# A change to a kernel

A Trainium2 kernel in raw Bass. Each change is traced through the code before it is run; then its result is given, and at the end why.

## The inputs

The reference program's inputs, by name, type and shape:

~~~text
x: float32 [1250, 1024]
src: int32 [21250]
dst: int32 [21250]
edge_weight: float32 [21250]
L0_gnn_bias: float32 [1024]
L0_ffn_router_w: float32 [8, 1024]
L0_ffn_w1: float32 [8, 512, 1024]
L0_ffn_b1: float32 [8, 512]
L0_ffn_w2: float32 [8, 1024, 512]
L0_ffn_b2: float32 [8, 1024]
~~~

## The kernel

This version passes the check below. Parts that the changes do not touch are left out, as marked.

~~~python
from contextlib import ExitStack
import concourse.bass as bass
from concourse import mybir
ALU = mybir.AluOpType
ACT = mybir.ActivationFunctionType
AX = mybir.AxisListType
F32 = mybir.dt.float32
F16 = mybir.dt.float16
I32 = mybir.dt.int32
U32 = mybir.dt.uint32
P = 128
N = 1250
D = 1024
KB = D // P
NE = 21250
E = 8
F = 512
FB = F // P
HALF = 512
EPS = 1e-5
SCALE = 64.0
TILES = (N + P - 1) // P
LAST = N - P
REPEAT = P * TILES - N
WIN = 64
WINS = D // WIN
GRP = 4
LEAST = 3
CHUNKS = (NE + P - 1) // P
NCH = 172
FAR = 2 ** 20
BIG = 512.0
CAP = N // P * P + 2 * P
DUMP = E * CAP
TILES_MAX = (2 * N + E * (P - 1)) // P
TMAX = 32
UNITS = 8
RING = UNITS // 2
MAGIC = 0x5F3759DF
H_ID, H_TRI, H_ONE, H_IOTA, H_END = 0, 128, 256, 384, 384 + D
S_ID, S_I64, S_I16, S_I8, S_CH, S_EB, S_MASK, S_DUMP, S_IT, S_SC, S_END = (
    0, 128, 192, 208, 216, 220, 228, 238, 258, 290, 291)
class Chain:
    def __init__(self, eng, sem, per):
        self.eng, self.sem, self.per, self.base, self.n = eng, sem, per, 0, 0
    def start(self, index):
        assert self.n in (0, self.per), (self.n, self.per)
        self.base, self.n = index * self.per, 0
    def inc(self, ins):
        self.n += 1
        ins.then_inc(self.sem, 1)
    def link(self, ins):
        self.inc(ins)
        self.eng.wait_ge(self.sem, self.base + self.n)
    def link_apart(self, ins, passed):
        self.link(ins)
        self.eng.sem_inc(passed, 1)
def build_program(nc, x, src, dst, edge_w, bias, router, w1u, w2u, b1, b2, c16, c32, ci, cl, out):
    ctx = ExitStack()
    with ctx:
        def sb(name, shape, dt):
            return ctx.enter_context(nc.sbuf_tensor(name, shape, dt))
        def sem(name):
            return ctx.enter_context(nc.semaphore(name))
        lists = nc.dram_tensor("lists", [DUMP + 4 * P, 4], I32).ap()
        rows = nc.dram_tensor("rows", [N, D], I32).ap()
        acc = nc.dram_tensor("acc", [N + P, D], F32).ap()
        k16 = sb("k16", [P, H_END], F16)
        k32 = sb("k32", [P, S_END], F32)
# ... lines 70 to 104 left out
        hT = xTs[:, 0]
        edge_i = xln2[:, 0:4 * P].bitcast(I32).rearrange("p (h j e) -> p h j e", h=2, j=2)
        edge_f = xln2[:, 4 * P:6 * P].rearrange("p (h e) -> p h e", h=2)
        tmp_i = xln2[:, 6 * P:8 * P].bitcast(I32).rearrange("p (h e) -> p h e", h=2)
        behind = slots[:, 0].rearrange("p a b c -> p (a b c)")[:, NCH * WIN:].bitcast(F32)
        eT = behind[:, 0:8 * P].rearrange("p (q n) -> p q n", q=4)
# ... lines 111 to 116 left out
        wrow = sb("wrow", [1, 6, WINS], F32)
        wtab = sb("wtab", [1, 5, WINS], I32)
        wpack = sb("wpack", [1, 2, WINS], I32)
        wlow = row2[:, 1, :].bitcast(F32)
        whigh = xb[:, 1, :]
# ... lines 122 to 128 left out
        logit = sb("logit", [P, 2, E], F32)
        m8 = sb("m8", [P, 8], F32)
        i8 = sb("i8", [P, 8], U32)
        idf = sb("idf", [P, 2], F32)
        nb = sb("nb", [P, 1], F32)
        ex = sb("ex", [P, 1], F32)
        gs = sb("gs", [P, 1], F32)
        ent = sb("ent", [P, 2, 2, 4], I32)
        pick = sb("pick", [P, 2, E], F32)
        mk = sb("mk", [P, 2, E], F16)
        mcum = sb("mcum", [P, 2, E], F16)
        pos = sb("pos", [P, 3, E], F32)
        slotf = sb("slotf", [P, 2], F32)
        slot_i = sb("slot_i", [P, 2, 2], I32)
        cnts = sb("cnts", [1, 6, E], F32)
        cnti = sb("cnti", [1, 4, E], I32)
        tf = sb("tf", [1, 6, TMAX], F32)
        ftab = sb("ftab", [1, 2, TMAX], I32)
        fmisc = sb("fmisc", [1, 3, E], I32)
        ents = sb("ents", [P, 8, 4], I32)
        gidx = sb("gidx", [P, 1], I32)
        dest_i = sb("dest_i", [P, 1], I32)
        psA = ctx.enter_context(nc.psum_tensor("psA", [P, 2, HALF], F32))
        psT = ctx.enter_context(nc.psum_tensor("psT", [P, 2, KB, P], F16))
        psW = ctx.enter_context(nc.psum_tensor("psW", [P, 4, HALF], F32))
        psG = (psA[:].rearrange("p a n -> p (a n)"), psW[:, 2:4, :].rearrange("p a n -> p (a n)"))
        psR = psW[:, 0]
        psK = psW[:, 1]
        psH = psW[:, 2]
        psHT = psW[:, 3].bitcast(F16).rearrange("p (s f n) -> p s f n", s=2, f=FB)
        s = {}
        for name in """k32_in consts_in edges_in biases_in ffn_bias_in bcast_in pads_set quant_done edges_turned
                       parts_done dst1h_done wtab_done range_turned range_done range_row stat_hi_done stat_lo_done
                       win_merged dve_passed pool_passed act_passed sp_passed brought wsplit_done xln_done hi1_done lo1_done xb_done t1_done t1_copied
                       gnn_done x1_done stats_done xln2_done hi2_done lo2_done t2_done t2_copied router_done
                       nb_done exp_done gate_done mask_done rank_done slot_done count_done table_done rws_done
                       lists_set mcum_zero wsplit_hi gidx_done
                       lo_done hi_done ents_in xs_in xs_done l1_done hsum_done gelu_done hhi_done hlo_done ht_done ht_copied l2_done
                       ysum_done y_done dest_done y_added out_done
                       xsT_copied c_edge c_rng c_ln c_rt c_rk c_tab c_row""".split():
            s[name] = sem(name)
        S = s
        src1h_ready = [sem(f"src1h_ready{g}") for g in range(GRP)]
        src1h_used = [sem(f"src1h_used{g}") for g in range(GRP)]
        x_in = [sem(f"x_in{h}") for h in range(2)]
        x1_out = [sem(f"x1_out{h}") for h in range(2)]
        row_out = [sem(f"row_out{h}") for h in range(2)]
        listed = [sem(f"listed{h}") for h in range(2)]
        unit_in = [sem(f"unit_in{r}") for r in range(UNITS)]
        ident = k16[:, H_ID:H_ID + P]
        tri = k16[:, H_TRI:H_TRI + P]
# ... lines 180 to 182 left out
        ident32 = k32[:, S_ID:S_ID + P]
        def tile_start(t):
            return P * t - REPEAT * (t // (TILES - 1))
        def tiles(body, eng):
            body(0, 0)
            body(1, 1)
            with eng.Fori(1, TILES // 2 - 1) as i:
                body(2 * i, 0)
                body(2 * i + 1, 1)
            for t in range(TILES - 2, TILES + 2):
                body(t, t % 2)
        def within(v, low, high):
            return v if isinstance(v, int) else v.with_bounds(min_val=low, max_val=high)
        def known(t, low):
            return t >= low if isinstance(t, int) else True
        def below(t, high):
            return t < high if isinstance(t, int) else True
        def stats_for(eng, w, stat_group):
            both = eng.value_load(wpack[0:1, 1, bass.ds(w, 1)], min_val=0, max_val=2 ** 12)
            begin, end = within(both >> 6, 0, NCH // GRP), within(both & 63, 0, NCH // GRP)
            with eng.If(end > begin):
                with eng.Fori(begin, end) as g:
                    stat_group(within(g, 0, NCH // GRP - 1))
        def experts_of(eng, i):
            v = eng.value_load(ftab[0:1, 0, bass.ds(i, 1)], min_val=0, max_val=127)
            return within(v & 7, 0, E - 1), within(v >> 4, 0, E - 1), (v & 8) > 0
        def window_range(eng, w):
            v = eng.value_load(wpack[0:1, 0, bass.ds(w, 1)], min_val=2, max_val=2 ** 24)
            return (within((v >> 6) & 255, 0, NCH - LEAST * GRP), within(v & 63, LEAST, NCH // GRP),
                    within(v >> 14, 0, WINS * NCH // GRP))
        block = ctx.enter_context(nc.Block())
        @block.sync
        def _(sp):
# ... lines 216 to 237 left out
            def load_x(t):
                sp.wait_ge(S["xb_done"], t - 1)
                sp.wait_ge(S["xln_done"], t - 1)
                sp.dma_start(xin[:, t % 2, :], x[bass.ds(tile_start(t), P), :]).then_inc(x_in[t % 2], 16)
            def load_unit(e, u, place):
                w = w1u if u < 4 else w2u
                sp.dma_start(staging[:, place, :], w[bass.ds(4 * e + u % 4, 1), :, :].rearrange("a p n -> (a p) n")
                             ).then_inc(unit_in[place], 16)
            def load_bias(e):
                if not (isinstance(e, int) and e == 0):
                    sp.wait_ge(S["ffn_bias_in"], 32 * e)
                    sp.sem_inc(S["sp_passed"], 1)
                place = ffn_bias[:, bass.ds(e & 3, 1), :].rearrange("p a n -> p (a n)")
                sp.dma_start(place[:, 0:F], b1[bass.ds(e, 1), :].to_broadcast([P, F])).then_inc(S["ffn_bias_in"], 16)
                sp.dma_start(place[:, F:F + D], b2[bass.ds(e, 1), :].to_broadcast([P, D])
                             ).then_inc(S["ffn_bias_in"], 16)
            load_x(2)
            for t in range(TILES + 1):
# ... lines 256 to 265 left out
                if u >= 0:
                    sp.wait_ge(S["x1_done"], u + 1)
                    sp.dma_start(acc[bass.ds(tile_start(u), P), :], x1[:, u % 2, :]).then_inc(x1_out[u % 2], 16)
                if t + 3 < TILES:
                    load_x(t + 3)
                if t in (2, 3):
                    load_bias(t - 2)
                if u >= 0:
                    sp.wait_ge(S["lo2_done"], u + 1)
                    sp.dma_start(rows[bass.ds(tile_start(u), P), :], row2[:, u % 2, :].bitcast(I32)
                                 ).then_inc(row_out[u % 2], 16)
            sp.wait_ge(S["t2_done"], TILES)
            for h in range(2):
                sp.wait_ge(row_out[h], 16 * (TILES // 2))
            sp.wait_ge(S["xs_in"], 16)
            for u in range(RING, UNITS):
                load_unit(1, u, u)
            with sp.Fori(2, E) as e:
                for u in range(UNITS):
                    sp.wait_ge(S["lo_done"], UNITS * (e - 1) + u + 1)
                    load_unit(e, u, u)
                load_bias(e)
            tiles_used = sp.value_load(fmisc[0:1, 1, E - 1:E], min_val=E, max_val=TILES_MAX)
            sp.wait_ge(S["y_added"], 16 * tiles_used)
            sp.dma_start(out, acc[0:N, :]).then_inc(S["out_done"], 16)
            sp.wait_ge(S["out_done"], 16)
        @block.gpsimd
        def _(pool):
            pool.memset(edge_i[:, 1], FAR)
            pool.memset(edge_f[:, 1, :], 0.0).then_inc(S["pads_set"], 1)
            pool.memset(ent[:], 0).then_inc(S["mcum_zero"], 1)
            pool.memset(mcum[:, 0, :], 0.0).then_inc(S["mcum_zero"], 1)
            def stat_group(g):
                shape = [P, GRP, WIN]
                pool.tensor_tensor(stat[:, bass.ds(GRP * g, GRP), WIN:2 * WIN], dst1h[:, bass.ds(GRP * g, GRP), :],
                                   whl[:, 1, bass.ds(GRP * g, GRP)].unsqueeze(2).to_broadcast(shape), ALU.mult
                                   ).then_inc(S["stat_lo_done"], GRP)
            def merge(j):
                pool.wait_ge(S["brought"], 2 * j + 2)
                if not isinstance(j, int) or j > 0:
                    pool.wait_ge(S["wsplit_done"], j)
                pool.tensor_tensor(wsum, whigh, wlow, ALU.add).then_inc(S["win_merged"], 1)
            def split_low(j):
                pool.wait_ge(S["wsplit_hi"], j + 1)
                hi = wT[:, 0, bass.ds(j, 1), :].rearrange("p a n -> p (a n)")
                lo = wT[:, 1, bass.ds(j, 1), :].rearrange("p a n -> p (a n)")
                pool.tensor_tensor(lo, wsum, hi, ALU.subtract).then_inc(S["wsplit_done"], 1)
            def low1(t, h):
                pool.wait_ge(S["hi1_done"], t + 1)
                pool.tensor_tensor(row1[:, h, D:2 * D], xln[:], row1[:, h, 0:D], ALU.subtract
                                   ).then_inc(S["lo1_done"], 1)
            def bias_sum(t, h):
                pool.wait_ge(x_in[h], 16 * (t // 2 + 1))
                if known(t, 2):
                    pool.wait_ge(S["x1_done"], t - 1)
                pool.tensor_tensor(xb[:, h, :], xin[:, h, :], biasb[:], ALU.add).then_inc(S["xb_done"], 1)
# ... lines 322 to 328 left out
            for w in range(3):
                stats_for(pool, w, stat_group)
            with pool.Fori(1, WINS // 2 - 1) as i:
                stats_for(pool, 2 * i + 1, stat_group)
                merge(i - 1)
# ... lines 334 to 339 left out
            def scatter(t, h):
                pool.wait_ge(S["slot_done"], t + 1)
                pool.wait_ge(S["gate_done"], t + 1)
                pool.sem_inc(S["pool_passed"], 1)
                for c in range(2):
                    pool.indirect_dma_start(
                        lists, bass.IndirectOffsetOnAxis(ap=slot_i[:, h, c:c + 1], axis=0), ent[:, h, c, :], None
                    ).then_inc(listed[h], 16)
            def gnn_tile(t, h):
                if below(t, TILES - 1):
                    bias_sum(t + 1, 1 - h)
                if known(t, 1) and below(t, TILES + 1):
                    low2(t - 1, 1 - h)
                if below(t, TILES - 2):
                    low1(t + 2, h)
                if known(t, 2):
                    scatter(t - 2, h)
            def low2(t, h):
                pool.wait_ge(S["hi2_done"], t + 1)
                pool.tensor_tensor(row2[:, h, D:2 * D], xln2[:], row2[:, h, 0:D], ALU.subtract
                                   ).then_inc(S["lo2_done"], 1)
            pool.wait_ge(S["lists_set"], 16)
            tiles(gnn_tile, pool)
            def gather(i):
                pool.wait_ge(S["ents_in"], 16 * (i + 1))
                if not (isinstance(i, int) and i == 0):
                    pool.wait_ge(S["xs_done"], i)
                    pool.wait_ge(S["xs_in"], 16 * i)
                pool.tensor_copy(gidx[:], ents[:, bass.ds(i & 7, 1), 0:1].rearrange("p a n -> p (a n)")
                                 ).then_inc(S["gidx_done"], 1)
                pool.wait_ge(S["gidx_done"], i + 1)
                pool.sem_inc(S["pool_passed"], 1)
                pool.indirect_dma_start(xs.bitcast(I32), None, rows, bass.IndirectOffsetOnAxis(ap=gidx[:, 0:1], axis=0)
                                        ).then_inc(S["xs_in"], 16)
            for h in range(2):
                pool.wait_ge(row_out[h], 16 * (TILES // 2))
            gather(0)
            gather(1)
            gather(2)
            pool.wait_ge(S["table_done"], 1)
            last = pool.value_load(fmisc[0:1, 2, E - 1:E], min_val=E - 1, max_val=TILES_MAX - 1)
            for h in range(2):
                pool.wait_ge(x1_out[h], 16 * (TILES // 2))
            def add_rows(i):
                pool.wait_ge(S["y_added"], 16 * i)
                pool.tensor_copy(dest_i[:], ents[:, bass.ds(i & 7, 1), 1:2].rearrange("p a n -> p (a n)")
                                 ).then_inc(S["dest_done"], 1)
                pool.wait_ge(S["dest_done"], i + 1)
                pool.wait_ge(S["y_done"], i + 1)
                pool.sem_inc(S["pool_passed"], 1)
                pool.indirect_dma_start(acc, bass.IndirectOffsetOnAxis(ap=dest_i[:, 0:1], axis=0), yout, None,
                                        compute_op=ALU.add).then_inc(S["y_added"], 16)
            with pool.Fori(0, last) as i:
                gather(i + 3)
                add_rows(i)
            add_rows(last)
        @block.scalar
        def _(act):
            def norm1(t, h, scales):
                if known(t, 1):
                    act.wait_ge(S["lo1_done"], t)
                act.activation(xln[:], xin[:, h, :], ACT.Identity, bias=scales[:, 1:2], scale=scales[:, 0:1]
                               ).then_inc(S["xln_done"], 1)
                act.wait_ge(S["xln_done"], t + 1)
                if known(t, 2):
                    act.wait_ge(S["t1_done"], t - 1)
                act.copy(row1[:, h, 0:D], xln[:]).then_inc(S["hi1_done"], 1)
# ... lines 407 to 415 left out
            def stat_group(g):
                one4, to4 = dst1h[:, bass.ds(GRP * g, GRP), :], stat[:, bass.ds(GRP * g, GRP), :]
                w4 = whl[:, 0, bass.ds(GRP * g, GRP)]
                for k in range(GRP):
                    ins = act.activation(to4[:, k, 0:WIN], one4[:, k, :], ACT.Copy, scale=w4[:, k:k + 1])
                ins.then_inc(S["stat_hi_done"], GRP)
            def bring(w, h):
                _, groups, before = window_range(act, w)
                act.wait_ge(src1h_used[GRP - 1], before + groups + 2)
                if h == 0 and not (isinstance(w, int) and w == 0):
                    act.wait_ge(S["win_merged"], w // 2)
                here = slice(WIN * h, WIN * h + WIN)
                act.copy(whigh[here], psW[0:WIN, 2 * h:2 * h + 2, :].rearrange("p a n -> p (a n)"))
                act.copy(wlow[here], psW[WIN:2 * WIN, 2 * h:2 * h + 2, :].rearrange("p a n -> p (a n)")
                         ).then_inc(S["brought"], 1)
            def split_high(j):
                act.wait_ge(S["win_merged"], j + 1)
                act.copy(wT[:, 0, bass.ds(j, 1), :].rearrange("p a n -> p (a n)"), wsum).then_inc(S["wsplit_hi"], 1)
# ... lines 434 to 448 left out
            def norm2(t, h, scales):
                if known(t, 1):
                    act.wait_ge(S["lo2_done"], t)
                act.activation(xln2[:], x1[:, h, :], ACT.Identity, bias=scales[:, 1:2], scale=scales[:, 0:1]
                               ).then_inc(S["xln2_done"], 1)
                act.wait_ge(S["xln2_done"], t + 1)
                if known(t, 2):
                    act.wait_ge(row_out[h], 16 * (t // 2))
                act.copy(row2[:, h, 0:D], xln2[:]).then_inc(S["hi2_done"], 1)
            def copy_t2(t):
                act.wait_ge(S["t2_done"], t + 1)
                if known(t, 1):
                    act.wait_ge(S["router_done"], t)
                act.copy(x2T, psT[:]).then_inc(S["t2_copied"], 1)
            def gnn_tile(t, h):
# ... lines 464 to 471 left out
                if known(t, 2):
                    act.wait_ge(S["nb_done"], t - 1)
                    if known(t, 3):
                        act.wait_ge(S["gate_done"], t - 2)
                    act.activation(ex[:], m8[:, 1:2], ACT.Exp, bias=nb[:], scale=1.0 / SCALE).then_inc(S["exp_done"], 1)
                if below(t, TILES - 2):
                    norm1(t + 2, h, ab[:, h, :, 0])
            def high_unit(u):
                r = u % RING
                act.wait_ge(unit_in[r], 16 * (u // RING + 1))
                act.activation(slots[:, 0, 0, u, :], staging[:, r, :], ACT.Copy, scale=SCALE).then_inc(S["hi_done"], 1)
            for t in range(TILES + 2):
                gnn_tile(t, t % 2)
            for h in range(2):
                act.wait_ge(listed[h], 32 * (TILES // 2))
            def load_entries(i):
                row = 0 if isinstance(i, int) and i == 0 else act.value_load(
                    ftab[0:1, 1, i:i + 1] if isinstance(i, int) else ftab[0:1, 1, bass.ds(i, 1)], min_val=0,
                    max_val=DUMP + 3 * P)
                if not (isinstance(i, int) and i == 0):
                    act.wait_ge(S["ents_in"], 16 * i)
                act.dma_start(ents[:, bass.ds(i & 7, 1), :].rearrange("p a n -> p (a n)"), lists[bass.ds(row, P), :]
                              ).then_inc(S["ents_in"], 16)
            load_entries(0)
            act.wait_ge(S["table_done"], 1)
            last = act.value_load(fmisc[0:1, 2, E - 1:E], min_val=E - 1, max_val=TILES_MAX - 1)
            for i in range(1, 4):
                load_entries(i)
            def gelu(i):
                act.wait_ge(S["hsum_done"], i + 1)
                act.activation(hgelu, hsum, ACT.Gelu).then_inc(S["gelu_done"], 1)
                act.wait_ge(S["gelu_done"], i + 1)
                act.copy(hsplit[:, 0, :], hgelu).then_inc(S["hhi_done"], 1)
            def gated(i):
                act.wait_ge(S["ysum_done"], i + 1)
                if not (isinstance(i, int) and i == 0):
                    act.wait_ge(S["y_added"], 16 * i)
                act.activation(yout, ysum, ACT.Copy,
                               scale=ents[:, bass.ds(i & 7, 1), 2:3].rearrange("p a n -> p (a n)").bitcast(F32)
                               ).then_inc(S["y_done"], 1)
            def split_high_units(e, units):
                for u in units:
                    act.wait_ge(unit_in[u], 16 * e + (48 if u < RING else 16))
                    to = slots[:, bass.ds((e + 1) & 1, 1), 0, u, :].rearrange("p a n -> p (a n)")
                    act.activation(to, staging[:, u, :], ACT.Copy, scale=SCALE).then_inc(S["hi_done"], 1)
            gelu(0)
            split_high_units(0, range(RING))
            with act.Fori(0, last) as i:
                e, _, first_tile = experts_of(act, i)
                gelu(i + 1)
                with act.If(first_tile):
                    split_high_units(e, range(RING, UNITS))
                load_entries(i + 4)
                e_next, _, first_next = experts_of(act, i + 1)
                act.wait_ge(S["l2_done"], i + 1)
                act.sem_inc(S["act_passed"], 1)
                with act.If(first_next):
                    split_high_units(e_next, range(RING))
                gated(i)
            gated(last)
            act.wait_ge(S["ents_in"], 16 * (last + 4))
            act.sem_inc(S["act_passed"], 1)
        @block.vector
        def _(dve):
            c_edge = Chain(dve, S["c_edge"], 10 ** 6)
            c_rng = Chain(dve, S["c_rng"], 10 ** 6)
            c_tab = Chain(dve, S["c_tab"], 10 ** 6)
            c_ln = Chain(dve, S["c_ln"], 16)
            c_rt = Chain(dve, S["c_rt"], 11)
            c_rk = Chain(dve, S["c_rk"], 4)
            def bn(src_tile, kind):
                for b in range(2):
                    c_ln.inc(dve.bn_stats(bn6[:, kind, b, :], src_tile[:, b * HALF:(b + 1) * HALF]))
            def scales(first, kinds, scale, bias):
                k = slice(first, first + kinds)
                dve.wait_ge(S["c_ln"], c_ln.base + c_ln.n)
                dve.sem_inc(S["dve_passed"], 1)
                for kind in range(first, first + kinds):
                    c_ln.inc(dve.bn_aggr(mv[:, kind, :], bn6[:, kind]))
                dve.wait_ge(S["c_ln"], c_ln.base + c_ln.n)
                m, y, z, q = (nwt[:, j, k] for j in range(4))
                c_ln.link(dve.tensor_scalar(m, mv[:, k, 1], EPS, None, ALU.add))
                c_ln.link(dve.tensor_scalar(y.bitcast(I32), m.bitcast(I32), -0.5, float(MAGIC), ALU.mult, ALU.add))
                c_ln.link(dve.tensor_tensor(z, m, y, ALU.mult))
                for three in (3.0, 12.0, 768.0):
                    c_ln.link(dve.tensor_tensor(q, z, y, ALU.mult))
                    if three < 768.0:
                        c_ln.inc(dve.scalar_tensor_tensor(z, q, -three, z, ALU.add, ALU.mult))
                    c_ln.link(dve.scalar_tensor_tensor(y, q, -three, y, ALU.add, ALU.mult))
                dve.tensor_scalar(scale, y, -1.0 / 8192, None, ALU.mult)
                dve.scalar_tensor_tensor(bias, mv[:, k, 0], 1.0 / 8192, y, ALU.mult, ALU.mult
                                         ).then_inc(S["stats_done"], 1)
# ... lines 564 to 570 left out
            L = c_edge.link
            dve.wait_ge(S["edges_in"], 16 * 9)
            dve.wait_ge(S["k32_in"], 16)
            c_edge.start(0)
            L(dve.tensor_scalar(tmp_i, edge_i[:, :, 1, :], 6, None, ALU.arith_shift_right))
            L(dve.tensor_copy(quant[:, :, 0, :], tmp_i))
            L(dve.tensor_scalar(tmp_i, edge_i[:, :, 1, :], WIN - 1, None, ALU.bitwise_and))
            c_edge.inc(dve.tensor_copy(quant[:, :, 1, :], tmp_i))
            c_edge.inc(dve.tensor_scalar(quant[:, :, 2, :], edge_i[:, :, 0, :], 1.0, None, ALU.add))
            L(dve.tensor_scalar(quant[:, :, 3, :], edge_f, SCALE, None, ALU.mult))
            dve.engine_nop().then_inc(S["quant_done"], 1)
            R = c_rng.link
            c_rng.start(0)
            c_rng.inc(dve.tensor_reduce(bmm[:, 0, :], quant[:, :, 0, :], AX.X, ALU.min))
            R(dve.tensor_reduce(bmm[:, 1, :], quant[:, :, 0, :], AX.X, ALU.max))
            wi = k32[:, S_I16:S_I16 + WINS]
            for h in range(2):
                R(dve.tensor_scalar(touch[:, h, 0, :], wi, bmm[:, 0, h:h + 1], None, ALU.is_ge))
                R(dve.scalar_tensor_tensor(touch[:, h, 1, :], wi, bmm[:, 1, h:h + 1], touch[:, h, 0, :], ALU.is_le, ALU.mult))
                R(dve.tensor_scalar(touch[:, h, 0, :], touch[:, h, 1, :], k32[:, S_CH + h:S_CH + h + 1], -BIG,
                                    ALU.mult, ALU.add))
                R(dve.tensor_scalar(touch[:, h, 1, :], touch[:, h, 1, :], k32[:, S_CH + 2 + h:S_CH + 3 + h], None, ALU.mult))
            R(dve.tensor_tensor(lohi[:].rearrange("p (a w) -> p a w", a=2), touch[:, 0], touch[:, 1], ALU.max))
            dve.engine_nop().then_inc(S["range_done"], 1)
            dve.wait_ge(S["edges_turned"], 1)
# ... lines 596 to 605 left out
            def R(ins):
                c_rng.inc(ins)
                w = filled[0]
                if w < WINS:
                    c_edge.inc(dve.scalar_tensor_tensor(srcw[:, w, :], eT[:, 0, 0:NCH], float(w), eT[:, 2, 0:NCH],
                                                        ALU.is_equal, ALU.mult))
                    filled[0] += 1
                dve.wait_ge(S["c_rng"], c_rng.base + c_rng.n)
# ... lines 614 to 619 left out
            R(dve.scalar_tensor_tensor(wrow[:, 2, :], wrow[:, 0, :], -1.0, wrow[:, 1, :], ALU.mult, ALU.min))
            R(dve.tensor_scalar(wrow[:, 2, :], wrow[:, 2, :], float(NCH - LEAST * GRP), None, ALU.min))
            R(dve.tensor_tensor(wrow[:, 3, :], wrow[:, 1, :], wrow[:, 2, :], ALU.subtract))
            R(dve.tensor_scalar(wrow[:, 3, :], wrow[:, 3, :], float(GRP - 1), None, ALU.add))
            R(dve.tensor_copy(wtab[:, 0:2, :], wrow[:, 2:4, :]))
            R(dve.tensor_scalar(wtab[:, 1, :], wtab[:, 1, :], 2, None, ALU.arith_shift_right))
            R(dve.tensor_scalar(wtab[:, 1, :], wtab[:, 1, :], float(LEAST), None, ALU.max))
            R(dve.tensor_copy(wrow[:, 3, :], wtab[:, 1, :]))
            R(dve.memset(wrow[:, 5, :], 1.0))
            R(dve.tensor_tensor_scan(wrow[:, 4, :], wrow[:, 5, :], wrow[:, 3, :], 0.0, ALU.mult, ALU.add))
            R(dve.tensor_tensor(wtab[:, 2, :], wrow[:, 4, :], wrow[:, 3, :], ALU.subtract))
            R(dve.scalar_tensor_tensor(wtab[:, 4, :], wtab[:, 1, :], float(GRP), wtab[:, 0, :], ALU.mult, ALU.add))
            R(dve.tensor_scalar(wtab[:, 4, :], wtab[:, 4, :], float(GRP - 1), None, ALU.add))
            R(dve.tensor_scalar(wtab[:, 4, :], wtab[:, 4, :], 2, None, ALU.arith_shift_right))
            R(dve.tensor_copy(wrow[:, 3, :], wtab[:, 4, :]))
            R(dve.tensor_tensor_scan(wrow[:, 4, :], wrow[:, 5, :], wrow[:, 3, :], 0.0, ALU.mult, ALU.max))
            R(dve.memset(wtab[:, 3, 0:1], 0))
            R(dve.tensor_copy(wtab[:, 4, :], wrow[:, 4, :]))
# ... lines 638 to 645 left out
            def onehots(g, w, c):
                hot4 = ring1h[:, bass.ds(GRP * (g & 1), GRP), :]
                src4 = srcw_flat[:, bass.ds(w * NCH + c, GRP)]
                for k in range(GRP):
                    dve.wait_ge(src1h_used[k], g + 1)
                    dve.tensor_scalar(hot4[:, k, :], iota1, src4[:, k:k + 1], None, ALU.is_equal
                                      ).then_inc(src1h_ready[k], 1)
            def window(w):
                first, groups, before = window_range(dve, w)
                for j in range(LEAST):
                    onehots(before + j, w, within(first + GRP * j, 0, NCH - GRP))
                with dve.If(groups > LEAST):
                    with dve.Fori(LEAST, groups) as j:
                        onehots(before + j, w, within(first + GRP * j, 0, NCH - GRP))
            with dve.Fori(0, WINS // 2) as i:
                window(2 * i)
                window(2 * i + 1)
            def copy_t1(t, h):
                dve.wait_ge(S["t1_done"], t + 1)
                if known(t, 2):
                    dve.wait_ge(S["gnn_done"], t - 1)
                dve.tensor_copy(xT[:, h], psT[:]).then_inc(S["t1_copied"], 1)
            copy_t1(0, 0)
            dve.wait_ge(S["brought"], WINS)
            dve.wait_ge(S["biases_in"], 16)
            c_tab.start(0)
            T_ = c_tab.link
            T_(dve.tensor_scalar(rws[:, :, 0:E], rw[:], SCALE, None, ALU.mult))
            T_(dve.scalar_tensor_tensor(rws[:, :, E:2 * E], rw[:], SCALE, rws[:, :, 0:E], ALU.mult, ALU.subtract))
            dve.engine_nop().then_inc(S["rws_done"], 1)
            def rank_slots(t, h):
                dve.wait_ge(S["rank_done"], t + 1)
                if known(t, 2):
                    dve.wait_ge(listed[h], 32 * (t // 2))
                c_rk.start(t)
                c_rk.link(dve.tensor_tensor(pos[:, 0, :], psK[:, 0:E], k32[:, S_EB:S_EB + E], ALU.add))
                c_rk.inc(dve.tensor_tensor(pos[:, 1, :], pos[:, 0, :], pick[:, 0, :], ALU.mult))
                c_rk.link(dve.tensor_tensor(pos[:, 2, :], pos[:, 0, :], pick[:, 1, :], ALU.mult))
                c_rk.link(dve.tensor_reduce(slotf[:], pos[:, 1:3, :], AX.X, ALU.add))
                dve.tensor_tensor(slot_i[:, h, :], slotf[:], dump_cols(t), ALU.add).then_inc(S["slot_done"], 1)
            def dump_cols(t):
                return k32[:, bass.ds(2 * t + S_DUMP, 2)]
            def mask_col(t):
                return k32[:, bass.ds(t + S_MASK, 1)]
            def entry_cols(t):
                return kdest[:, bass.ds(4 * t, 4)].rearrange("p (c a) -> p c a", a=2)
            def route(t, h):
                dve.wait_ge(S["router_done"], t + 1)
                c_rt.start(t)
                K = c_rt.link
                K(dve.tensor_copy(logit[:, 0, :], psR[:, 0:E]))
                c_rt.link_apart(dve.tensor_tensor(logit[:, 1, :], logit[:, 0, :], psR[:, E:2 * E], ALU.add), S["dve_passed"])
                c_rt.link_apart(dve.max(m8[:], logit[:, 1, :]), S["dve_passed"])
                K(dve.max_index(i8[:], m8[:], logit[:, 1, :]))
                dve.tensor_scalar(nb[:], m8[:, 0:1], -1.0 / SCALE, None, ALU.mult).then_inc(S["nb_done"], 1)
                K(dve.tensor_copy(idf[:], i8[:, 0:2]))
                c_rt.inc(dve.tensor_scalar(pick[:, 0, :], k32[:, S_I8:S_I8 + E], idf[:, 0:1], mask_col(t), ALU.is_equal, ALU.mult))
                K(dve.tensor_scalar(pick[:, 1, :], k32[:, S_I8:S_I8 + E], idf[:, 1:2], mask_col(t), ALU.is_equal, ALU.mult))
                if known(t, 1):
                    dve.wait_ge(S["rank_done"], t)
                    dve.wait_ge(S["mask_done"], t)
                K(dve.tensor_tensor(mk[:, 0, :], pick[:, 0, :], pick[:, 1, :], ALU.add))
                dve.tensor_tensor(mcum[:, 1 - h, :], mcum[:, h, :], mk[:, 0, :], ALU.add).then_inc(S["mask_done"], 1)
                dve.wait_ge(S["exp_done"], t + 1)
                if known(t, 2):
                    dve.wait_ge(listed[h], 32 * (t // 2))
                c_rt.inc(dve.tensor_copy(ent[:, h, :, 0:2], entry_cols(t)))
                K(dve.tensor_scalar(gs[:], ex[:], 1.0, None, ALU.add))
                K(dve.reciprocal(ent[:, h, 0, 2:3].bitcast(F32), gs[:]))
                dve.tensor_tensor(ent[:, h, 1, 2:3].bitcast(F32), ex[:], ent[:, h, 0, 2:3].bitcast(F32), ALU.mult
                                  ).then_inc(S["gate_done"], 1)
            def low_unit(t):
                dve.wait_ge(S["hi_done"], t - 1)
                u = t - 2
                hi = slots[:, 0, 0, bass.ds(u, 1), :].rearrange("p a n -> p (a n)")
                lo = slots[:, 0, 1, bass.ds(u, 1), :].rearrange("p a n -> p (a n)")
                st = staging[:, bass.ds(u % RING, 1), :].rearrange("p a n -> p (a n)")
                dve.scalar_tensor_tensor(lo, st, SCALE, hi, ALU.mult, ALU.subtract).then_inc(S["lo_done"], 1)
            def residual(t, h):
                dve.wait_ge(S["gnn_done"], t + 1)
                dve.wait_ge(S["xb_done"], t + 1)
                if known(t, 2):
                    dve.wait_ge(x1_out[h], 16 * (t // 2))
                    dve.wait_ge(S["xln2_done"], t - 1)
                dve.scalar_tensor_tensor(x1[:, h, :], psG[h], 1.0 / SCALE, xb[:, h, :],
                                         ALU.mult, ALU.add).then_inc(S["x1_done"], 1)
# ... lines 732 to 746 left out
                if one or two:
                    first = 0 if one else 1
                    kinds = 2 if one and two else 1
                    scales(first, kinds, ab[:, h, 0, first:first + kinds], ab[:, h, 1, first:first + kinds])
                if known(t, 2) and below(t, TILES):
                    low_unit(t)
                if known(t, 2):
                    route(t - 2, h)
                if below(t, TILES - 1):
                    copy_t1(t + 1, 1 - h)
                if known(t, 2):
                    rank_slots(t - 2, h)
            dve.wait_ge(S["mcum_zero"], 2)
            tiles(gnn_tile, dve)
            dve.wait_ge(S["count_done"], 1)
            T_(dve.tensor_copy(cnts[:, 0, :], psR[0:1, 0:E]))
            T_(dve.tensor_scalar(cnts[:, 1, :], cnts[:, 0, :], float(P - 1), None, ALU.add))
            T_(dve.tensor_copy(cnti[:, 0, :], cnts[:, 1, :]))
            T_(dve.tensor_scalar(cnti[:, 0, :], cnti[:, 0, :], 7, None, ALU.arith_shift_right))
            T_(dve.tensor_scalar(cnts[:, 2, :], cnti[:, 0, :], 1.0, None, ALU.max))
            T_(dve.memset(cnts[:, 3, :], 1.0))
            T_(dve.tensor_tensor_scan(cnts[:, 4, :], cnts[:, 3, :], cnts[:, 2, :], 0.0, ALU.mult, ALU.add))
            T_(dve.tensor_copy(fmisc[:, 1, :], cnts[:, 4, :]))
            T_(dve.tensor_scalar(fmisc[:, 2, :], cnts[:, 4, :], -1.0, None, ALU.add))
            T_(dve.tensor_tensor(fmisc[:, 0, :], cnts[:, 0, :], k32[0:1, S_EB:S_EB + E], ALU.add))
            ti = k32[0:1, S_IT:S_IT + TMAX]
            T_(dve.tensor_tensor(tt[:, 0], ti.unsqueeze(2).to_broadcast([1, TMAX, E]),
                                 cnts[:, 4, :].unsqueeze(1).to_broadcast([1, TMAX, E]), ALU.is_ge))
            T_(dve.tensor_tensor(tt[:, 1], tt[:, 0], cnts[:, 2, :].unsqueeze(1).to_broadcast([1, TMAX, E]), ALU.mult))
            T_(dve.tensor_reduce(tf[:, 0, :], tt[:, 0], AX.X, ALU.add))
            T_(dve.tensor_reduce(tf[:, 1, :], tt[:, 1], AX.X, ALU.add))
            T_(dve.tensor_scalar(tf[:, 2, :], tf[:, 0, :], float(E - 1), None, ALU.min))
            T_(dve.tensor_tensor(tf[:, 3, :], ti, tf[:, 1, :], ALU.subtract))
            T_(dve.tensor_scalar(tf[:, 5, :], tf[:, 3, :], 0.0, None, ALU.is_equal))
            T_(dve.scalar_tensor_tensor(tf[:, 5, :], tf[:, 2, :], float(E - 1), tf[:, 5, :], ALU.is_lt, ALU.mult))
            T_(dve.scalar_tensor_tensor(tf[:, 5, :], tf[:, 5, :], 8.0, tf[:, 2, :], ALU.mult, ALU.add))
            T_(dve.scalar_tensor_tensor(ftab[:, 0, 0:TMAX - 1], tf[:, 2, 1:TMAX], 16.0, tf[:, 5, 0:TMAX - 1],
                                        ALU.mult, ALU.add))
            T_(dve.tensor_scalar(tf[:, 4, :], tf[:, 3, :], float(P), None, ALU.mult))
            T_(dve.scalar_tensor_tensor(ftab[:, 1, :], tf[:, 2, :], float(CAP), tf[:, 4, :], ALU.mult, ALU.add))
            dve.engine_nop().then_inc(S["table_done"], 1)
            last = dve.value_load(fmisc[0:1, 2, E - 1:E], min_val=E - 1, max_val=TILES_MAX - 1)
            def copy_rows(i):
                dve.wait_ge(S["xs_done"], i + 1)
                dve.tensor_copy(xsT, psT[:]).then_inc(S["xsT_copied"], 1)
            def sum_h(i, e):
                dve.wait_ge(S["l1_done"], i + 1)
                dve.wait_ge(S["ffn_bias_in"], 32 * e + 32)
                if not (isinstance(i, int) and i == 0):
                    dve.wait_ge(S["gelu_done"], i)
                bias1 = ffn_bias[:, bass.ds(e & 3, 1), 0:F].rearrange("p a n -> p (a n)")
                dve.scalar_tensor_tensor(hsum, psH, 1.0 / SCALE, bias1, ALU.mult, ALU.add).then_inc(S["hsum_done"], 1)
            def sum_y(i, e):
                dve.wait_ge(S["l2_done"], i + 1)
                if not (isinstance(i, int) and i == 0):
                    dve.wait_ge(S["y_done"], i)
                bias2 = ffn_bias[:, bass.ds(e & 3, 1), F:F + D].rearrange("p a n -> p (a n)")
                dve.scalar_tensor_tensor(ysum, psA[:].rearrange("p a n -> p (a n)"), 1.0 / SCALE, bias2,
                                         ALU.mult, ALU.add).then_inc(S["ysum_done"], 1)
            def split_h(i):
                dve.wait_ge(S["hhi_done"], i + 1)
                dve.tensor_tensor(hsplit[:, 1, :], hgelu, hsplit[:, 0, :], ALU.subtract).then_inc(S["hlo_done"], 1)
            def copy_h(i):
                dve.wait_ge(S["ht_done"], i + 1)
                dve.tensor_copy(hT[:, :, 0:FB, :], psHT).then_inc(S["ht_copied"], 1)
# ... lines 812 to 816 left out
            def next_weights(e, first_tile, units):
                with dve.If(first_tile):
                    for u in units:
                        dve.wait_ge(S["hi_done"], UNITS * (e + 1) + u + 1)
                        base = slots[:, bass.ds((e + 1) & 1, 1), :, u, :].rearrange("p a s n -> p (a s) n")
                        dve.scalar_tensor_tensor(base[:, 1, :], staging[:, u, :], SCALE, base[:, 0, :],
                                                 ALU.mult, ALU.subtract).then_inc(S["lo_done"], 1)
            with dve.Fori(0, last) as i:
                e0, e1, first_tile = experts_of(dve, i)
                next_weights(e0, first_tile, range(RING))
# ... lines 827 to 832 left out
                next_weights(e0, first_tile, range(RING + 2, UNITS))
            sum_y(last, E - 1)
        @block.tensor
        def _(pe):
# ... lines 837 to 851 left out
            def turn(rows, out_t, done):
                for part in range(2):
                    for k in range(KB):
                        ins = pe.transpose(out_t[:, part, k, :], rows[:, part * D + k * P:part * D + (k + 1) * P], ident)
                ins.then_inc(done, 1)
            def turn1(t, h):
                pe.wait_ge(S["lo1_done"], t + 1)
                if known(t, 1):
                    pe.wait_ge(S["t1_copied"], t)
                if known(t, 3):
                    pe.wait_ge(S["t2_copied"], t - 2)
                turn(row1[:, h, :], psT, S["t1_done"])
# ... lines 864 to 875 left out
            def window(w, h):
                first, groups, before = window_range(pe, w)
                if not isinstance(w, int):
                    pe.wait_ge(S["brought"], w - 1)
                for j in range(LEAST):
                    group(before + j, within(first + GRP * j, 0, NCH - GRP), h, j == 0)
                with pe.If(groups > LEAST):
                    with pe.Fori(LEAST, groups) as j:
                        group(before + j, within(first + GRP * j, 0, NCH - GRP), h, False)
# ... lines 885 to 891 left out
            def rank(t, h):
                pe.wait_ge(S["mask_done"], t + 1)
                if known(t, 1):
                    pe.wait_ge(S["slot_done"], t)
                pe.matmul(psK[:, 0:E], tri, mk[:, 0, :], start=True, stop=False)
                pe.matmul(psK[:, 0:E], ones, mcum[:, h, :], start=False, stop=True).then_inc(S["rank_done"], 1)
            def turn2(t, h):
                pe.wait_ge(S["lo2_done"], t + 1)
                pe.wait_ge(S["t1_copied"], t + 3 if below(t, TILES - 2) and not isinstance(t, int) else min(t + 3, TILES))
                if known(t, 1):
                    pe.wait_ge(S["t2_copied"], t)
                turn(row2[:, h, :], psT, S["t2_done"])
            def router_mm(t):
                pe.wait_ge(S["t2_copied"], t + 1)
                if known(t, 1):
                    pe.wait_ge(S["mask_done"], t)
                for part in range(2):
                    for k in range(KB):
                        ins = pe.matmul(psR[:, 0:2 * E], x2T[:, part, k, :], rws[:, k, :],
                                        start=(part == 0 and k == 0), stop=(part == 1 and k == KB - 1))
                ins.then_inc(S["router_done"], 1)
            def products(t, h, blocks):
                for k in blocks:
                    for part, wpart in ((0, 0), (0, 1), (1, 0)):
                        for b in range(2):
                            ins = pe.matmul(psG[h][:, b * HALF:(b + 1) * HALF], xT[:, h, part, k, :],
                                            wT[:, wpart, k, b * HALF:(b + 1) * HALF],
                                            start=(k == 0 and part == 0 and wpart == 0), stop=(k == KB - 1 and part == 1))
                if blocks[-1] == KB - 1:
                    ins.then_inc(S["gnn_done"], 1)
            def gnn_tile(t, h):
# ... lines 923 to 935 left out
                    turn1(t + 1, 1 - h)
                if now:
                    products(t, h, (4, 5))
                if known(t, 2):
                    rank(t - 2, h)
                if isinstance(t, int) and t == 0:
                    pe.wait_ge(S["wsplit_done"], WINS // 2)
                    pe.wait_ge(S["rws_done"], 1)
                if now:
                    products(t, h, (6, 7))
            pe.wait_ge(S["wsplit_done"], WINS // 2 - 1)
            tiles(gnn_tile, pe)
            pe.wait_ge(S["mask_done"], TILES)
            pe.matmul(psR[:, 0:E], ones, mcum[:, 0, :], start=True, stop=True).then_inc(S["count_done"], 1)
            pe.wait_ge(S["table_done"], 1)
            last = pe.value_load(fmisc[0:1, 2, E - 1:E], min_val=E - 1, max_val=TILES_MAX - 1)
            def turn_rows(i):
                pe.wait_ge(S["xs_in"], 16 * (i + 1))
                if not (isinstance(i, int) and i == 0):
                    pe.wait_ge(S["xsT_copied"], i)
                turn(xs, psT, S["xs_done"])
            def layer1(i, e):
                pe.wait_ge(S["xsT_copied"], i + 1)
                if not (isinstance(i, int) and i == 0):
                    pe.wait_ge(S["hsum_done"], i)
                pe.wait_ge(S["lo_done"], UNITS * e + RING)
                slot = slots[:, bass.ds(e & 1, 1)].rearrange("p o a b n -> p (o a) b n")
                for k in range(KB):
                    cols = slice((k % 2) * F, (k % 2) * F + F)
                    for part, wpart in ((0, 0), (0, 1), (1, 0)):
                        ins = pe.matmul(psH, xsT[:, part, k, :], slot[:, wpart, k // 2, cols],
                                        start=(k == 0 and part == 0 and wpart == 0), stop=(k == KB - 1 and part == 1))
                ins.then_inc(S["l1_done"], 1)
            def turn_h(i):
                pe.wait_ge(S["hlo_done"], i + 1)
                if not (isinstance(i, int) and i == 0):
                    pe.wait_ge(S["ht_copied"], i)
                for part in range(2):
                    for f in range(FB):
                        ins = pe.transpose(psHT[:, part, f, :], hsplit[:, part, f * P:(f + 1) * P], ident)
                ins.then_inc(S["ht_done"], 1)
# ... lines 977 to 992 left out
            turn_h(0)
            with pe.Fori(0, last) as i:
                e0, e1, _ = experts_of(pe, i)
                layer1(i + 1, e1)
                turn_rows(i + 2)
                layer2(i, e0)
                turn_h(i + 1)
            layer2(last, E - 1)
def constants(np):
    p = np.arange(P)
    k16 = np.zeros((P, H_END), np.float16)
    k16[:, H_ID:H_ID + P] = np.eye(P)
    k16[:, H_TRI:H_TRI + P] = p[:, None] < p[None, :]
    k16[:, H_ONE:H_ONE + P] = 1
    k16[:, H_IOTA:H_IOTA + D] = np.arange(1, D + 1)
    k32 = np.zeros((P, S_END), np.float32)
# ... lines 1009 to 1029 left out
def kernel(x, src, dst, edge_weight, L0_gnn_bias, L0_ffn_router_w, L0_ffn_w1, L0_ffn_b1, L0_ffn_w2, L0_ffn_b2):
# ... lines 1031 to 1033 left out
    def lay(a):
        return np.ascontiguousarray(a)
    k16, k32, kd, pads = constants(np)
# ... lines 1037 to 1047 left out
    args = {name: nc.dram_tensor(name, a.shape, mybir.dt.from_np(a.dtype), kind="ExternalInput").ap()
            for name, a in arrays.items()}
    out = nc.dram_tensor("out", (N, D), F32, kind="ExternalOutput").ap()
# ... lines 1051 to 1054 left out
~~~

## The check

Each version is built for the chip and then run in the instruction-level simulator with its race detector on. The run must end, and the outputs must be finite and agree with the reference within bounds. A version can fail by a data race, a semaphore race, a deadlock, NaN or inf, wrong values, a read of memory that it has not written, or a refusal by the build. The simulator fills memory that was never written with NaN and refuses most reads of bytes that still belong to an earlier tile.

## Change 1, to the kernel above

~~~diff
--- before.py
+++ after.py
@@ -141,10 +141,12 @@
         slotf = sb("slotf", [P, 2], F32)
         slot_i = sb("slot_i", [P, 2, 2], I32)
         cnts = sb("cnts", [1, 6, E], F32)
-        cnti = sb("cnti", [1, 4, E], I32)
+        cnti = sb("cnti", [1, E], I32)
         tf = sb("tf", [1, 6, TMAX], F32)
         ftab = sb("ftab", [1, 2, TMAX], I32)
-        fmisc = sb("fmisc", [1, 3, E], I32)
+        last_tile = sb("last_tile", [1, E], I32)
+        before = sb("before", [1, TILES + 1], F32)
+        needed = sb("needed", [1, TILES], I32)
         ents = sb("ents", [P, 8, 4], I32)
         gidx = sb("gidx", [P, 1], I32)
         dest_i = sb("dest_i", [P, 1], I32)
@@ -161,7 +163,7 @@
                        parts_done dst1h_done wtab_done range_turned range_done range_row stat_hi_done stat_lo_done
                        win_merged dve_passed pool_passed act_passed sp_passed brought wsplit_done xln_done hi1_done lo1_done xb_done t1_done t1_copied
                        gnn_done x1_done stats_done xln2_done hi2_done lo2_done t2_done t2_copied router_done
-                       nb_done exp_done gate_done mask_done rank_done slot_done count_done table_done rws_done
+                       nb_done exp_done gate_done mask_done rank_done slot_done count_done table_done needed_done rws_done
                        lists_set mcum_zero wsplit_hi gidx_done
                        lo_done hi_done ents_in xs_in xs_done l1_done hsum_done gelu_done hhi_done hlo_done ht_done ht_copied l2_done
                        ysum_done y_done dest_done y_added out_done
@@ -285,10 +287,14 @@
                     sp.wait_ge(S["lo_done"], UNITS * (e - 1) + u + 1)
                     load_unit(e, u, u)
                 load_bias(e)
-            tiles_used = sp.value_load(fmisc[0:1, 1, E - 1:E], min_val=E, max_val=TILES_MAX)
-            sp.wait_ge(S["y_added"], 16 * tiles_used)
-            sp.dma_start(out, acc[0:N, :]).then_inc(S["out_done"], 16)
-            sp.wait_ge(S["out_done"], 16)
+            sp.wait_ge(S["needed_done"], 1)
+            with sp.Fori(0, TILES) as t:
+                tiles_needed = sp.value_load(needed[0:1, bass.ds(t, 1)], min_val=E - 1, max_val=TILES_MAX)
+                sp.wait_ge(S["y_added"], 16 * tiles_needed)
+                start = within(tile_start(t), 0, N - P)
+                sp.dma_start(out[bass.ds(start, P), :], acc[bass.ds(start, P), :]
+                             ).then_inc(S["out_done"], 16)
+            sp.wait_ge(S["out_done"], 16 * TILES)
         @block.gpsimd
         def _(pool):
             pool.memset(edge_i[:, 1], FAR)
@@ -377,7 +383,7 @@
             gather(1)
             gather(2)
             pool.wait_ge(S["table_done"], 1)
-            last = pool.value_load(fmisc[0:1, 2, E - 1:E], min_val=E - 1, max_val=TILES_MAX - 1)
+            last = pool.value_load(last_tile[0:1, E - 1:E], min_val=E - 1, max_val=TILES_MAX - 1)
             for h in range(2):
                 pool.wait_ge(x1_out[h], 16 * (TILES // 2))
             def add_rows(i):
@@ -494,7 +500,7 @@
                               ).then_inc(S["ents_in"], 16)
             load_entries(0)
             act.wait_ge(S["table_done"], 1)
-            last = act.value_load(fmisc[0:1, 2, E - 1:E], min_val=E - 1, max_val=TILES_MAX - 1)
+            last = act.value_load(last_tile[0:1, E - 1:E], min_val=E - 1, max_val=TILES_MAX - 1)
             for i in range(1, 4):
                 load_entries(i)
             def gelu(i):
@@ -538,7 +544,7 @@
             c_tab = Chain(dve, S["c_tab"], 10 ** 6)
             c_ln = Chain(dve, S["c_ln"], 16)
             c_rt = Chain(dve, S["c_rt"], 11)
-            c_rk = Chain(dve, S["c_rk"], 4)
+            c_rk = Chain(dve, S["c_rk"], 5)
             def bn(src_tile, kind):
                 for b in range(2):
                     c_ln.inc(dve.bn_stats(bn6[:, kind, b, :], src_tile[:, b * HALF:(b + 1) * HALF]))
@@ -673,11 +679,13 @@
             T_(dve.tensor_scalar(rws[:, :, 0:E], rw[:], SCALE, None, ALU.mult))
             T_(dve.scalar_tensor_tensor(rws[:, :, E:2 * E], rw[:], SCALE, rws[:, :, 0:E], ALU.mult, ALU.subtract))
             dve.engine_nop().then_inc(S["rws_done"], 1)
+            c_tab.inc(dve.memset(cnts[:, 3, :], 1.0))
             def rank_slots(t, h):
                 dve.wait_ge(S["rank_done"], t + 1)
                 if known(t, 2):
                     dve.wait_ge(listed[h], 32 * (t // 2))
                 c_rk.start(t)
+                c_rk.inc(dve.tensor_copy(before[0:1, bass.ds(t, 1)], psK[0:1, E - 1:E]))
                 c_rk.link(dve.tensor_tensor(pos[:, 0, :], psK[:, 0:E], k32[:, S_EB:S_EB + E], ALU.add))
                 c_rk.inc(dve.tensor_tensor(pos[:, 1, :], pos[:, 0, :], pick[:, 0, :], ALU.mult))
                 c_rk.link(dve.tensor_tensor(pos[:, 2, :], pos[:, 0, :], pick[:, 1, :], ALU.mult))
@@ -759,16 +767,13 @@
             dve.wait_ge(S["mcum_zero"], 2)
             tiles(gnn_tile, dve)
             dve.wait_ge(S["count_done"], 1)
-            T_(dve.tensor_copy(cnts[:, 0, :], psR[0:1, 0:E]))
-            T_(dve.tensor_scalar(cnts[:, 1, :], cnts[:, 0, :], float(P - 1), None, ALU.add))
-            T_(dve.tensor_copy(cnti[:, 0, :], cnts[:, 1, :]))
-            T_(dve.tensor_scalar(cnti[:, 0, :], cnti[:, 0, :], 7, None, ALU.arith_shift_right))
-            T_(dve.tensor_scalar(cnts[:, 2, :], cnti[:, 0, :], 1.0, None, ALU.max))
-            T_(dve.memset(cnts[:, 3, :], 1.0))
+            counts = psR[0:1, 0:E]
+            T_(dve.tensor_scalar(cnti[:], counts, float(P - 1), None, ALU.add))
+            T_(dve.tensor_scalar(cnti[:], cnti[:], 7, None, ALU.arith_shift_right))
+            T_(dve.tensor_scalar(cnts[:, 2, :], cnti[:], 1.0, None, ALU.max))
             T_(dve.tensor_tensor_scan(cnts[:, 4, :], cnts[:, 3, :], cnts[:, 2, :], 0.0, ALU.mult, ALU.add))
-            T_(dve.tensor_copy(fmisc[:, 1, :], cnts[:, 4, :]))
-            T_(dve.tensor_scalar(fmisc[:, 2, :], cnts[:, 4, :], -1.0, None, ALU.add))
-            T_(dve.tensor_tensor(fmisc[:, 0, :], cnts[:, 0, :], k32[0:1, S_EB:S_EB + E], ALU.add))
+            c_tab.inc(dve.tensor_copy(before[:, TILES:TILES + 1], counts[:, E - 1:E]))
+            c_tab.inc(dve.tensor_scalar(last_tile[:], cnts[:, 4, :], -1.0, None, ALU.add))
             ti = k32[0:1, S_IT:S_IT + TMAX]
             T_(dve.tensor_tensor(tt[:, 0], ti.unsqueeze(2).to_broadcast([1, TMAX, E]),
                                  cnts[:, 4, :].unsqueeze(1).to_broadcast([1, TMAX, E]), ALU.is_ge))
@@ -785,7 +790,10 @@
             T_(dve.tensor_scalar(tf[:, 4, :], tf[:, 3, :], float(P), None, ALU.mult))
             T_(dve.scalar_tensor_tensor(ftab[:, 1, :], tf[:, 2, :], float(CAP), tf[:, 4, :], ALU.mult, ALU.add))
             dve.engine_nop().then_inc(S["table_done"], 1)
-            last = dve.value_load(fmisc[0:1, 2, E - 1:E], min_val=E - 1, max_val=TILES_MAX - 1)
+            T_(dve.tensor_scalar(needed[:], before[:, 1:TILES + 1], float(P - 1), None, ALU.add))
+            T_(dve.tensor_scalar(needed[:], needed[:], 7, None, ALU.arith_shift_right))
+            dve.tensor_scalar(needed[:], needed[:], cnts[:, 4, E - 2:E - 1], None, ALU.add).then_inc(S["needed_done"], 1)
+            last = dve.value_load(last_tile[0:1, E - 1:E], min_val=E - 1, max_val=TILES_MAX - 1)
             def copy_rows(i):
                 dve.wait_ge(S["xs_done"], i + 1)
                 dve.tensor_copy(xsT, psT[:]).then_inc(S["xsT_copied"], 1)
@@ -948,7 +956,7 @@
             pe.wait_ge(S["mask_done"], TILES)
             pe.matmul(psR[:, 0:E], ones, mcum[:, 0, :], start=True, stop=True).then_inc(S["count_done"], 1)
             pe.wait_ge(S["table_done"], 1)
-            last = pe.value_load(fmisc[0:1, 2, E - 1:E], min_val=E - 1, max_val=TILES_MAX - 1)
+            last = pe.value_load(last_tile[0:1, E - 1:E], min_val=E - 1, max_val=TILES_MAX - 1)
             def turn_rows(i):
                 pe.wait_ge(S["xs_in"], 16 * (i + 1))
                 if not (isinstance(i, int) and i == 0):
~~~

### Trace

1. The diff, hunk by hunk.
- `cnti` shrinks to [1, E]; `fmisc` is replaced by `last_tile` [1,8] I32, `before` [1,11] F32, `needed` [1,10] I32.
- New semaphore `needed_done`.
- SP: the single `out <- acc[0:N]` DMA becomes `Fori(0, TILES)`, with a load of `needed[t]`, a wait on `y_added` and a 128-row DMA at `tile_start(t)` on `out_done`; final wait `16 * TILES`.
- Pool, Act, DVE and PE read `last` from `last_tile`.
- `c_rk` per-trip count 4 to 5.
- The memset of `cnts[:, 3]` moves up behind `rws_done`, with `c_tab.inc`.
- `rank_slots` copies `psK[0:1, 7]` into `before[t]`.
- The table code reads `psR` directly; `before[10]` and `last_tile` are written with `c_tab.inc`.
- Three DVE instructions build `needed` after `table_done` and raise `needed_done`.

2. Constants. TILES = 10, REPEAT = 1280 − 1250 = 30. `tile_start(t) = 128t − 30·(t // 9)`: 0, 128, …, tile 8 = 1024, tile 9 = 1152 − 30 = 1122. Tile 8 covers rows 1024–1151 and tile 9 covers 1122–1249. Rows 1122–1151 lie in both.

3. `c_rk` count. `rank_slots` now does inc, link, inc, link, link: 5 increments, equal to `per = 5`. For t = 0 the waits are 2, 4, 5; for t = 9 the base is 45 and they are 47, 49, 50. The count agrees. The copy reads one PSUM input on DVE into F32 SBUF, which is legal. Can the next `rank` matmul overwrite `psK` under it? PE waits `slot_done >= t`, and the `slot_done` instruction follows `c_rk.link` waits that include the copy. Closed by that link.

4. Value of `before[t]`. `rank(t)` computes `tri`ᵀ·`mk` + `ones`ᵀ·`mcum[:, h]`. With `tri[p, m] = p < m`, output row 0 of the first term is zero, so row 0, column 7 is the count of expert-7 entries before tile t. `rank_slots(t - 2)` runs for t = 2..11, writing `before[0..9]`; `before[10]` comes from `counts[:, 7]`. All eleven elements are written before `before[:, 1:11]` is read.

5. Name clash? `before` is also a local in `window`, `bring` and PE's `window`, assigned inside those functions. `rank_slots` and the table code see the outer tensor, since the DVE body does not rebind the name in the printed lines. The left-out DVE lines are not guessed at.

6. `c_tab` chain. After `start(0)`: two links (1, 2), the memset inc (3). The first table link waits 4, which includes the memset, so the scan reads written ones. The `inc` writes of `before[10]` and `last_tile` follow the linked scan; the next `T_` on `tt[:, 0]` waits for the running total, covering both before `table_done`. Every `last` load follows `table_done` (DVE's by its own links). The first `tensor_scalar` writes count + 127 into I32, an integer value, exact. `cnts[:, 0]` and `cnts[:, 1]` lose their readers with their writers.

7. Late read of `psR`. `before[10]` reads `psR` = `psW[:, 0]` after `count_done`. PE then waits on `table_done`, which step 6 places after that read, so no matmul is in that bank at the time.

8. `needed`. `needed[t] = ((before[t+1] + 127) >> 7) + cnts[4, 6]`: tiles of experts 0–6 plus the expert-7 tiles holding entries from node tiles 0..t. Entries are ranked in tile order, so each row of tile t is finished after `needed[t]` additions. The minimum is 7 = E − 1, inside `min_val`. The last instruction has an I32 input, an F32 pointer scalar on partition 0 and follows a link. SP loads only after `needed_done`. The maximum is at most `last + 1`, and `add_rows` gives `16·(last + 1)`, so the waits can be met: no deadlock.

9. `y_added` waits. `add_rows(i)` waits `y_added >= 16·i` before issuing, so one such DMA is in flight at a time and every multiple of 16 is a full completion. SP's new waits fall on multiples of 16. No ambiguity there. `x1_out` stores to `acc` precede the first `add_rows` through Pool's waits, and `needed >= 7` carries that to SP.

10. Reads of `acc` beside later additions. Example: expert 7 has about 2·1250/8 ≈ 312 entries, three tiles, preceded by B tiles. `needed[0]` = B + 1, so the copy of rows 0–127 is issued while `add_rows(B+1)` and `add_rows(B+2)` are still to come. Those carry `acc` whole as destination, with row indices from `dest_i`. By step 8 their real rows belong to later node tiles; pad destinations come from `constants`, which is left out. By rows actually touched the accesses are disjoint; by declared operand they overlap with nothing ordering them. The Trainium skill does not say which of the two a detector uses, so this is a possible race.

11. Writes to `out`. Trip t = 8 issues a DMA into `out[1024:1152]`, trip t = 9 into `out[1122:1250]`. Between them SP waits only on `y_added`; the sole `out_done` wait is after the loop. Does the shared queue order them? The Trainium skill, DMA: Bandwidth & Descriptors, states that each HWDGE copy is split over up to 16 engines, that completion is not FIFO per issuing engine, and that the only ordering is a wait on the first DMA's semaphore. No line orders DMA 8 against DMA 9, and both write rows 1122–1151. This write-after-write pair exists on every input and schedule. Both would carry the same values if tile 9's repeated rows are masked, so it shows as a race, not as wrong numbers.

12. Does the similar overlap in the `acc` and `rows` stores have a guard that `out` lacks? Those sit among per-tile waits and partly left-out lines (256–265), on separate semaphores per parity; nothing of that reaches the new loop, whose whole body is printed.

13. `out_done`. Ten DMAs share it, with one wait at 160, the full total. Only all increments together meet it, so it is sound.

14. Build. SBUF grows by some tens of bytes, one semaphore is added. `t // 9` on a loop register and dynamic slices on both DRAM sides are bounded by `within(..., 0, N - P)` = 1122, so rows end at 1249, in bounds. A refusal is a small residual risk.

15. Weighing. Counts, table values and semaphores close (steps 3–9, 13). Two unordered DRAM pairs remain: the early `acc` reads beside expert 7's later scatter-adds (step 10, possible, met earlier if counted) and the overlapping `out` writes of tiles 8 and 9 (step 11, present on every schedule). Both are of the same kind. The forecast is a data race on DRAM.

Verdict before the run: it fails with a data race (chance of passing: 17 in 100).

### Result

The version failed with a data race.

~~~text
RaceCondition: Single-core race (core 0)
WRITE(out) without proper synchronization with prior op WRITE(out) that updates out_done to 144, but this WRITE only waited on out_done >= 0. Both are SDMA packets (numbered per (queue, engine) ring, over the whole run, in the order their producers registered them): prior is packets on HWDGE queue of SP (qSPDynamicHW) engines 0,1,2,3,4,5,6,7,8,9,10,11,12,13,14,15 (#130 on engine 0); current is packets on HWDGE queue of SP (qSPDynamicHW) engines 0,1,2,3,4,5,6,7,8,9,10,11,12,13,14,15 (#131 on engine 0): the two DMAs spray these bytes over their engines differently (or the simulator does not know [cut]
Prior Instruction I-296 :  SP DMACopy out=[dt.float32@out_set:R[SP_tmp_294][[8192, 16], [1, 8192]], R64[SP_bcreg0_lo:SP_bcreg0_hi], R64[SP_bcreg1_lo:SP_bcreg1_hi]] in=[dt.float32@acc_set:R[SP_tmp_294][[8192, 16], [1, 8192]], R64[SP_bcreg0_lo:SP_bcreg0_hi], R64[SP_bcreg1_lo:SP_bcreg1_hi]] queue=qSPDynamicHW mode=Copy oob_is_err=True cce_op=AluOpType.bypass single_packet=False ant_dge_precooked=False  update:S[out_done]+=16
Current Instruction I-296 :  SP DMACopy out=[dt.float32@out_set:R[SP_tmp_294][[8192, 16], [1, 8192]], R64[SP_bcreg0_lo:SP_bcreg0_hi], R64[SP_bcreg1_lo:SP_bcreg1_hi]] in=[dt.float32@acc_set:R[SP_tmp_294][[8192, 16], [1, 8192]], R64[SP_bcreg0_lo:SP_bcreg0_hi], R64[SP_bcreg1_lo:SP_bcreg1_hi]] queue=qSPDynamicHW mode=Copy oob_is_err=True cce_op=AluOpType.bypass single_packet=False ant_dge_precooked=False  update:S[out_done]+=16
~~~

## Trying a fix

Step 11 found it: `out_done` to 144 is trip 8's copy, the current `WRITE(out)` waiting on `>= 0` is trip 9's, and both touch rows 1122 to 1151. The message is cut. Each copy needs the preceding ones' full `out_done` count, waited for before its issue.

~~~diff
--- before.py
+++ after.py
@@ -293,4 +293,5 @@
                 sp.wait_ge(S["y_added"], 16 * tiles_needed)
                 start = within(tile_start(t), 0, N - P)
+                sp.wait_ge(S["out_done"], 16 * t)
                 sp.dma_start(out[bass.ds(start, P), :], acc[bass.ds(start, P), :]
                              ).then_inc(S["out_done"], 16)
~~~

Before trip t exactly t copies have been issued, so `16 * t` is their full total; trip 9 waits for 144 and trip 8's write has landed. Trip 0 waits for 0, so nothing deadlocks. `load_entries` waits on and raises `ents_in` in the same form. The reported pair came after every earlier `acc` read had been accepted, which weighs against step 10's race. A hidden value or semaphore fault remains a small risk. Chance of passing: 88 in 100.

The patched version passed the check.

The run confirms that the reported write pair is gone and that nothing else is flagged; the patched version was not run on a chip. The patch cures the fault but adds more order than needed: "Each copy needs the preceding ones' full `out_done` count" is false, since trips 0 to 7 write disjoint rows and only trip 9 needs trip 8's. It gives up the overlap among the `out` copies, while the early copying stays.

## Why change 1 failed

The rule that decides the case comes from the Trainium skill, DMA: Bandwidth & Descriptors: one queue does not order the writes of two DMAs; a wait for the first one's full completion count, made before the second is issued, does. The original kernel was protected by writing `out` in one DMA.

On a chip the writes would be unordered too. If tile 9's repeated rows are masked, both carry the same finished `acc` values and nothing is harmed; if not, trip 8 could copy unfinished rows. The mask is built in `constants`, partly left out; not run on a chip.

The trace in hindsight. The forecast was right. Step 11 decided it, on step 2's overlap of rows 1122–1151. Step 14 is false in saying that SBUF grows: by the declared shapes, `cnti` and `fmisc` held 128 + 96 = 224 bytes, and `cnti`, `last_tile`, `before` and `needed` hold 32 + 32 + 44 + 40 = 148, so the declared bytes shrink by 76; this did not bear on the result. Step 10's possible race, early `acc` reads beside later scatter-adds, has no added guard in the patched version: the new wait orders the copies among themselves and holds back no addition. The check passed, so the detector does not object to it on these inputs; its safety on a chip rests on step 8 and on the pad destinations. Step 14's doubt about a refusal is settled: the version built. Steps 5, 10 and 12 rested on left-out lines, and step 11's "same values" on the unseen mask; step 10's count of 312 entries was an illustrative guess.

To carry over. When one store to an output is split into per-tile DMAs, list each tile's row range, above all a last tile shifted back to fit. Ranges that overlap are made safe by disjoint bounds or by a wait on the earlier DMA's completion semaphore before the later one is issued; a shared queue does not order one DMA's write after another's.
